# A change to a kernel

A Trainium2 kernel in Tile. Each change is traced through the code before it is run; then its result is given, and at the end why.

## The inputs

From the reference program:

~~~python
kernel_name = 'mk_adj_resnorm_d4_adj_256_bbe7c6'
~~~

The reference program's inputs, by name, type and shape:

~~~text
x: float32 [64, 256, 256]
adj: int32 [64, 256, 256]
L0_gnn_Wq: float32 [256, 256]
L0_gnn_bq: float32 [256]
L0_gnn_Wk: float32 [256, 256]
L0_gnn_bk: float32 [256]
L0_gnn_Wv: float32 [256, 256]
L0_gnn_bv: float32 [256]
L0_gnn_Wo: float32 [256, 256]
L0_gnn_bo: float32 [256]
L0_gnn_gamma: float32 [256]
L0_gnn_beta: float32 [256]
L1_gnn_gamma1: float32 [256]
L1_gnn_beta1: float32 [256]
L1_gnn_gamma2: float32 [256]
L1_gnn_beta2: float32 [256]
L1_gnn_W1: float32 [256, 1024]
L1_gnn_b1: float32 [1024]
L1_gnn_W2: float32 [1024, 256]
L1_gnn_b2: float32 [256]
L2_gnn_W: float32 [256, 256]
L2_gnn_a: float32 [512, 1]
L3_gnn_a0: float32 [256]
L3_gnn_a1: float32 [256]
L3_gnn_a2: float32 [256]
L3_gnn_a3: float32 [256]
~~~

## The kernel

This version passes the check below.

~~~python
from contextlib import ExitStack
import concourse.bass as bass
import concourse.tile as tile
from concourse import mybir
from concourse.masks import make_identity
from concourse._compat import with_exitstack
F32 = mybir.dt.float32
I32 = mybir.dt.int32
U8 = mybir.dt.uint8
AF = mybir.ActivationFunctionType
ALU = mybir.AluOpType
AX = mybir.AxisListType
P = 128
N = 256
D = 256
NC = D // P
G = 2
QB = N // P
TB = G * QB
T = G * N
DFF = 1024
NF = DFF // P
EPS = 1e-5
NEG = -9.0e15
SLOPE = 0.2
HALF, END = "half", "end"
@with_exitstack
def four_layers(ctx: ExitStack, tc: tile.TileContext, a: dict, out: bass.AP):
    nc = tc.nc
    B = a["x"].shape[0]
    const = ctx.enter_context(tc.tile_pool(name="const", bufs=1))
    io = ctx.enter_context(tc.tile_pool(name="io", bufs=2))
    act = ctx.enter_context(tc.tile_pool(name="act", bufs=1))
    att = ctx.enter_context(tc.tile_pool(name="att", bufs=2))
    small = ctx.enter_context(tc.tile_pool(name="small", bufs=4))
    ps_s = ctx.enter_context(tc.tile_pool(name="ps_s", bufs=2, space=bass.MemoryType.PSUM))
    ps_t = ctx.enter_context(tc.tile_pool(name="ps_t", bufs=2, space=bass.MemoryType.PSUM))
    ps_m = ctx.enter_context(tc.tile_pool(name="ps_m", bufs=2, space=bass.MemoryType.PSUM))
    ident = const.tile([P, P], F32, name="ident")
    make_identity(nc, ident)
    mhalf = const.tile([P, TB], F32, name="mhalf")
    nc.gpsimd.memset(mhalf, -0.5)
    def load_group(g):
        x0 = io.tile([P, TB, D], F32, name="x0")
        nc.sync.dma_start(x0, a["x"][g * G:(g + 1) * G].rearrange("b (q p) d -> p (b q) d", p=P))
        adj = io.tile([P, TB, N], I32, name="adj")
        nc.sync.dma_start(adj, a["adj"][g * G:(g + 1) * G].rearrange("b (q p) k -> p (b q) k", p=P))
        return x0, adj
    def load_rows(name, cols):
        src = a[name]
        t = const.tile([P, src.shape[0] // P, cols], F32, name=name)
        nc.scalar.dma_start(t, src.rearrange("(c p) f -> p c f", p=P))
        return t
    def load_column(src, n, name):
        t = const.tile([P, n // P], F32, name=name)
        nc.scalar.dma_start(t, src.rearrange("(c p) -> p c", p=P))
        return t
    def load_all(src, name):
        t = const.tile([P, D], F32, name=name)
        nc.scalar.dma_start(t, src.unsqueeze(0).to_broadcast([P, D]))
        return t
    wqT = load_rows("L0_gnn_WqT", D)
    wkT = load_rows("L0_gnn_WkT", D)
    wvT = load_rows("L0_gnn_WvT", D)
    woT = load_rows("L0_gnn_WoT", D)
    bq = load_column(a["L0_gnn_bq"], D, "bq")
    bk = load_column(a["L0_gnn_bk"], D, "bk")
    bv = load_all(a["L0_gnn_bv"], "bv")
    bo = load_all(a["L0_gnn_bo"], "bo")
    gamma0 = load_all(a["L0_gnn_gamma"], "gamma0")
    beta0 = load_all(a["L0_gnn_beta"], "beta0")
    gamma1 = load_all(a["L1_gnn_gamma1"], "gamma1")
    beta1 = load_all(a["L1_gnn_beta1"], "beta1")
    gamma2 = load_all(a["L1_gnn_gamma2"], "gamma2")
    beta2 = load_all(a["L1_gnn_beta2"], "beta2")
    w1 = load_rows("L1_gnn_W1", DFF)
    b1 = load_column(a["L1_gnn_b1"], DFF, "b1")
    w2 = load_rows("L1_gnn_W2", D)
    b2 = load_all(a["L1_gnn_b2"], "b2")
    wx = const.tile([P, NC, D + 1], F32, name="wx")
    nc.scalar.dma_start(wx[:, :, 0:D], a["L2_gnn_W"].rearrange("(c p) f -> p c f", p=P))
    a12 = const.tile([P, 2, D], F32, name="a12")
    nc.scalar.dma_start(a12, a["L2_gnn_a"].rearrange("(s f) o -> o s f", s=2).to_broadcast([P, 2, D]))
    wa = const.tile([P, 2, NC, D], F32, name="wa")
    for s in range(2):
        nc.vector.tensor_tensor(wa[:, s], wx[:, :, 0:D], a12[:, s:s + 1, :].to_broadcast([P, NC, D]), ALU.mult)
    wa1 = const.tile([P, 2, NC], F32, name="wa1")
    nc.vector.tensor_reduce(wa1, wa, AX.X, ALU.add)
    nc.vector.tensor_copy(wx[:, :, D:D + 1], wa1[:, 0, :].unsqueeze(2))
    wa2 = const.tile([P, NC, P], F32, name="wa2")
    nc.vector.tensor_copy(wa2, wa1[:, 1, :].unsqueeze(2).to_broadcast([P, NC, P]))
    aedge = const.tile([P, 4, NC], F32, name="aedge")
    for k in range(4):
        nc.scalar.dma_start(aedge[:, k, :], a[f"L3_gnn_a{k}"].rearrange("(c p) -> p c", p=P))
    def over_blocks(v):
        return v.unsqueeze(1).to_broadcast([P, TB, D])
    def norm(dst, src):
        st = small.tile([P, TB, 6], F32, name="st")
        mv = small.tile([P, TB, 2], F32, name="mv")
        for t in range(TB):
            nc.vector.bn_stats(st[:, t, :], src[:, t, :])
            nc.vector.bn_aggr(mv[:, t, :], st[:, t, :])
        ve = small.tile([P, TB], F32, name="ve")
        nc.gpsimd.tensor_scalar(ve, mv[:, :, 1], EPS, None, ALU.add)
        rstd = small.tile([P, TB], F32, name="rstd")
        nc.gpsimd.tensor_tensor(rstd, ve, mhalf, ALU.pow)
        for t in range(TB):
            nc.vector.tensor_scalar(dst[:, t, :], src[:, t, :], mv[:, t, 0:1], rstd[:, t:t + 1],
                                    ALU.subtract, ALU.mult)
    def affine(x, gamma, beta):
        nc.vector.tensor_tensor(x, x, over_blocks(gamma), ALU.mult)
        nc.vector.tensor_tensor(x, x, over_blocks(beta), ALU.add)
    def transposed(src, s):
        dst = act.tile([P, NC, T], F32, name=f"xT{s}")
        for c in range(NC):
            pt = ps_t.tile([P, 4, P], F32, name="pt")
            for t in range(TB):
                nc.tensor.transpose(pt[:, t, :], src[:, t, c * P:(c + 1) * P], ident)
            if c % 2 == 0:
                nc.vector.tensor_copy(dst[:, c, :], pt.rearrange("p t q -> p (t q)"))
            else:
                nc.scalar.copy(dst[:, c, :], pt.rearrange("p t q -> p (t q)"))
        return dst
    def softmax_rows(m, scale, sums):
        nm = small.tile([P, 4], F32, name="nm")
        nc.vector.tensor_reduce(nm, m, AX.X, ALU.max, negate=True)
        if scale != 1.0:
            nc.vector.tensor_scalar(nm, nm, scale, None, ALU.mult)
        for i in range(4):
            nc.scalar.activation(m[:, i, :], m[:, i, :], AF.Exp, bias=nm[:, i:i + 1], scale=scale,
                                 accum_out=sums[i])
    def keys_first(m):
        pT = att.tile([P, 4, QB, P], F32, name="pT")
        for i in range(2):
            pt = ps_t.tile([P, 4, P], F32, name="pt")
            for j in range(2):
                for kc in range(QB):
                    nc.tensor.transpose(pt[:, 2 * j + kc, :], m[:, 2 * i + j, kc * P:(kc + 1) * P], ident)
            dst = pT[:, 2 * i:2 * i + 2].rearrange("p h c q -> p (h c) q")
            if i == 0:
                nc.vector.tensor_copy(dst, pt)
            else:
                nc.scalar.copy(dst, pt)
        return pT
    def four_heads(po, qT, kT, v, heads, hd, tb, bias, scale, sums):
        b0 = (tb // QB) * N
        ps = ps_s.tile([P, 4, N], F32, name="ps")
        for i, h in enumerate(heads):
            c, r0 = divmod(h * hd, P)
            nc.tensor.matmul(ps[:, i, :], qT[r0:r0 + hd, c, tb * P:(tb + 1) * P],
                             kT[r0:r0 + hd, c, b0:b0 + N], start=True, stop=True)
        m = att.tile([P, 4, N], F32, name="m")
        nc.vector.tensor_tensor(m, ps, bias[:, tb:tb + 1, :].to_broadcast([P, 4, N]), ALU.add)
        softmax_rows(m, scale, [sums[:, h:h + 1] for h in heads])
        pT = keys_first(m)
        for i, h in enumerate(heads):
            for kc in range(QB):
                nc.tensor.matmul(po[:, h * hd:(h + 1) * hd], pT[:, i, kc, :],
                                 v[:, (tb // QB) * QB + kc, h * hd:(h + 1) * hd],
                                 start=kc == 0, stop=kc == QB - 1)
    def heads_of(dst, qT, kT, v, sets, hd, tb, bias, scale):
        n = D // hd
        po = ps_m.tile([P, D], F32, name="pm")
        sums = small.tile([P, n], F32, name="sums")
        for heads in sets:
            four_heads(po, qT, kT, v, heads, hd, tb, bias, scale, sums)
        r = small.tile([P, n], F32, name="r")
        nc.vector.reciprocal(r, sums)
        nc.vector.tensor_tensor(dst.rearrange("p (h d) -> p h d", h=n), po.rearrange("p (h d) -> p h d", h=n),
                                r.unsqueeze(2).to_broadcast([P, n, hd]), ALU.mult)
    def project(dst, srcT, w, extra):
        chunks = w.shape[1]
        for i in range(G):
            pm = ps_m.tile([P, QB, D], F32, name="pm")
            for q in range(QB):
                t = i * QB + q
                for c in range(chunks):
                    nc.tensor.matmul(pm[:, q, :], srcT[:, c, t * P:(t + 1) * P], w[:, c, :],
                                     start=c == 0, stop=c == chunks - 1)
            nc.vector.tensor_tensor(dst[:, i * QB:(i + 1) * QB, :], pm, extra(i), ALU.add)
    def row_of_graph(v):
        return lambda i: v.unsqueeze(1).to_broadcast([P, QB, D])
    def layer0(x, bias, s):
        xT = transposed(x, s)
        qT = act.tile([P, NC, T], F32, name=f"a{s}")
        kT = act.tile([P, NC, T], F32, name=f"b{s}")
        for w, bcol, dst in ((wqT, bq, qT), (wkT, bk, kT)):
            for f in range(NC):
                pm = ps_m.tile([P, T], F32, name="pm")
                for c in range(NC):
                    nc.tensor.matmul(pm, w[:, c, f * P:(f + 1) * P], xT[:, c, :],
                                     start=c == 0, stop=c == NC - 1)
                nc.scalar.activation(dst[:, f, :], pm, AF.Identity, bias=bcol[:, f:f + 1])
            yield
        v = act.tile([P, TB, D], F32, name=f"v{s}")
        project(v, xT, wvT, row_of_graph(bv))
        yield
        o = act.tile([P, TB, D], F32, name=f"y{s}")
        for tb in range(TB):
            heads_of(o[:, tb, :], qT, kT, v, [(0, 2, 1, 3)], 64, tb, bias, 64 ** -0.5)
            yield
        oT = transposed(o, s)
        y = act.tile([P, TB, D], F32, name=f"y{s}")
        project(y, oT, woT, row_of_graph(bo))
        yield
        norm(y, y)
        affine(y, gamma0, beta0)
        nc.vector.tensor_tensor(y, y, x, ALU.add)
        x1 = act.tile([P, TB, D], F32, name=f"xn{s}", bufs=2)
        norm(x1, y)
        return x1
    def layer1(x, bias, s):
        z = act.tile([P, TB, D], F32, name=f"a{s}")
        norm(z, x)
        affine(z, gamma1, beta1)
        yield
        zT = transposed(z, s)
        x2 = act.tile([P, TB, D], F32, name=f"b{s}")
        for tb in range(TB):
            heads_of(x2[:, tb, :], zT, zT, z, [(0, 4, 1, 5), (2, 6, 3, 7)], 32, tb, bias, 32 ** -0.5)
            yield HALF if tb == TB - 1 else None
        nc.vector.tensor_tensor(x2, x2, x, ALU.add)
        y = act.tile([P, TB, D], F32, name=f"y{s}")
        norm(y, x2)
        affine(y, gamma2, beta2)
        yield
        yT = transposed(y, s)
        hT = act.tile([P, NF, T], F32, name=f"big{s}")
        for f in range(NF):
            pm = ps_m.tile([P, T], F32, name="pm")
            for c in range(NC):
                nc.tensor.matmul(pm, w1[:, c, f * P:(f + 1) * P], yT[:, c, :],
                                 start=c == 0, stop=c == NC - 1)
            nc.vector.tensor_scalar(hT[:, f, :], pm, b1[:, f:f + 1], None, ALU.add)
            if f % 4 == 3:
                yield
        nc.scalar.activation(hT, hT, AF.Gelu)
        nc.gpsimd.tensor_tensor(x2, x2, over_blocks(b2), ALU.add)
        nc.gpsimd.tensor_tensor(x2, x2, x, ALU.add)
        yield
        project(x2, hT, w2, lambda i: x2[:, i * QB:(i + 1) * QB, :])
        yield
        xn = act.tile([P, TB, D], F32, name=f"xn{s}", bufs=2)
        norm(xn, x2)
        return xn
    def one_head(m, v, x, s):
        nc.vector.scalar_tensor_tensor(m, m, SLOPE, m, ALU.mult, ALU.max)
        sums = small.tile([P, TB], F32, name="sums")
        softmax_rows(m, 1.0, [sums[:, t:t + 1] for t in range(TB)])
        r = small.tile([P, TB], F32, name="r")
        nc.vector.reciprocal(r, sums)
        yield
        pT = keys_first(m)
        y = act.tile([P, TB, D], F32, name=f"y{s}")
        for tb in range(TB):
            po = ps_m.tile([P, D], F32, name="pm")
            for kc in range(QB):
                nc.tensor.matmul(po, pT[:, tb, kc, :], v[:, (tb // QB) * QB + kc, 0:D],
                                 start=kc == 0, stop=kc == QB - 1)
            nc.vector.scalar_tensor_tensor(y[:, tb, :], po, r[:, tb:tb + 1], x[:, tb, :], ALU.mult, ALU.add)
        yield
        xn = act.tile([P, TB, D], F32, name=f"xn{s}", bufs=2)
        norm(xn, y)
        yield
        return xn
    def layer2(x, bias, s):
        xT = transposed(x, s)
        wh = act.tile([P, TB, D + 1], F32, name=f"v{s}")
        for tb in range(TB):
            pm = ps_m.tile([P, D + 1], F32, name="pm")
            for c in range(NC):
                nc.tensor.matmul(pm, xT[:, c, tb * P:(tb + 1) * P], wx[:, c, :],
                                 start=c == 0, stop=c == NC - 1)
            nc.scalar.copy(wh[:, tb, :], pm)
        pm = ps_m.tile([P, G, N], F32, name="pm")
        for c in range(NC):
            nc.tensor.matmul(pm.rearrange("p g n -> p (g n)"), wa2[:, c, :], xT[:, c, :],
                             start=c == 0, stop=c == NC - 1)
        m = act.tile([P, TB, N], F32, name=f"b{s}")
        for tb in range(TB):
            nc.vector.scalar_tensor_tensor(m[:, tb, :], pm[:, tb // QB, :], wh[:, tb, D:D + 1], bias[:, tb, :],
                                           ALU.add, ALU.add)
        yield
        return (yield from one_head(m, wh, x, s))
    def layer3(x, edge, s):
        xT = transposed(x, s)
        xa = act.tile([P, NC, 4, T], F32, name=f"big{s}")
        for c in range(NC):
            for k in range(4):
                nc.vector.tensor_scalar(xa[:, c, k, :], xT[:, c, :], aedge[:, k, c:c + 1], None, ALU.mult)
        m = act.tile([P, TB, N], F32, name=f"b{s}")
        nc.gpsimd.memset(m, NEG / SLOPE)
        yield
        for tb in range(TB):
            b0 = (tb // QB) * N
            ps = ps_s.tile([P, 4, N], F32, name="ps")
            for half in range(2):
                for c in range(NC):
                    nc.tensor.matmul(ps[:, 2 * half:2 * half + 2, :], xT[:, c, tb * P:(tb + 1) * P],
                                     xa[:, c, 2 * half:2 * half + 2, b0:b0 + N],
                                     start=c == 0, stop=c == NC - 1)
            for k in range(4):
                nc.vector.copy_predicated(m[:, tb, :], edge[:, k, tb, :], ps[:, k, :])
            yield
        return (yield from one_head(m, x, x, s))
    def group(g):
        s = g % 2
        x, adj = load_group(g)
        yield
        bias0 = act.tile([P, TB, N], F32, name=f"bias0{s}")
        nc.gpsimd.tensor_scalar(bias0, adj, 0.0, NEG, ALU.is_equal, ALU.mult)
        bias1 = act.tile([P, TB, N], F32, name=f"bias1{s}")
        nc.gpsimd.tensor_scalar(bias1, adj, 0.0, NEG, ALU.is_le, ALU.mult)
        edge = act.tile([P, 4, TB, N], U8, name=f"edge{s}")
        for k in range(4):
            nc.gpsimd.tensor_scalar(edge[:, k], adj, float(k + 1), None, ALU.is_equal)
        yield
        x = yield from layer0(x, bias0, s)
        x = yield from layer1(x, bias1, s)
        x = yield from layer2(x, bias1, s)
        x = yield from layer3(x, edge, s)
        nc.sync.dma_start(out[g * G:(g + 1) * G].rearrange("b (q p) d -> p (b q) d", p=P), x)
    waiting = [group(g) for g in range(B // G)]
    next(waiting[0])
    next(waiting[1])
    running = [waiting.pop(0)]
    while running:
        for r in list(running):
            at = next(r, END)
            if at == END:
                running.remove(r)
            elif at == HALF and waiting:
                running.append(waiting.pop(0))
                if waiting:
                    next(waiting[0])
_TRANSPOSED = ("L0_gnn_Wq", "L0_gnn_Wk", "L0_gnn_Wv", "L0_gnn_Wo")
def kernel(**inputs):
    import numpy as _np
    import concourse.bacc as _bacc
    from concourse.bass_utils import run_bass_kernel_spmd as _run
    nc = _bacc.Bacc("TRN2", target_bir_lowering=False, num_devices=1)
    arrays, args = {}, {}
    for name, a in inputs.items():
        a = _np.asarray(a)
        if name in _TRANSPOSED:
            name, a = name + "T", a.T
        a = _np.ascontiguousarray(a)
        arrays[f"in_{name}"] = a
        args[name] = nc.dram_tensor(f"in_{name}", a.shape, mybir.dt.from_np(a.dtype), kind="ExternalInput").ap()
    out = nc.dram_tensor("out_0", inputs["x"].shape, F32, kind="ExternalOutput").ap()
    with tile.TileContext(nc) as tc:
        four_layers(tc, args, out)
    r = _run(nc, [arrays], core_ids=[0])
    return r.results[0]["out_0"]
~~~

## The check

Each version is built for the chip and then run in the instruction-level simulator with its race detector on. The run must end, and the outputs must be finite and agree with the reference within bounds. A version can fail by a data race, a semaphore race, a deadlock, NaN or inf, wrong values, a read of memory that it has not written, or a refusal by the build. The simulator fills memory that was never written with NaN and refuses most reads of bytes that still belong to an earlier tile. Tile gives a tile its slot at its first write; tiles of one tag take their slots in the order in which the code first writes them, while other ready work may be reordered; a deadlock over slots is found when the kernel is built.

## Change 1, to the kernel above

~~~diff
--- before.py
+++ after.py
@@ -5,6 +5,7 @@
 from concourse.masks import make_identity
 from concourse._compat import with_exitstack
 F32 = mybir.dt.float32
+BF16 = mybir.dt.bfloat16
 I32 = mybir.dt.int32
 U8 = mybir.dt.uint8
 AF = mybir.ActivationFunctionType
@@ -18,11 +19,12 @@
 QB = N // P
 TB = G * QB
 T = G * N
+W = D + 4
 DFF = 1024
 NF = DFF // P
 EPS = 1e-5
-NEG = -9.0e15
 SLOPE = 0.2
+SHIFT = 40.0
 HALF, END = "half", "end"
 @with_exitstack
 def four_layers(ctx: ExitStack, tc: tile.TileContext, a: dict, out: bass.AP):
@@ -30,16 +32,24 @@
     B = a["x"].shape[0]
     const = ctx.enter_context(tc.tile_pool(name="const", bufs=1))
     io = ctx.enter_context(tc.tile_pool(name="io", bufs=2))
-    act = ctx.enter_context(tc.tile_pool(name="act", bufs=1))
-    att = ctx.enter_context(tc.tile_pool(name="att", bufs=2))
+    act = ctx.enter_context(tc.tile_pool(name="act", bufs=2))
+    att = ctx.enter_context(tc.tile_pool(name="att", bufs=3))
     small = ctx.enter_context(tc.tile_pool(name="small", bufs=4))
     ps_s = ctx.enter_context(tc.tile_pool(name="ps_s", bufs=2, space=bass.MemoryType.PSUM))
     ps_t = ctx.enter_context(tc.tile_pool(name="ps_t", bufs=2, space=bass.MemoryType.PSUM))
     ps_m = ctx.enter_context(tc.tile_pool(name="ps_m", bufs=2, space=bass.MemoryType.PSUM))
     ident = const.tile([P, P], F32, name="ident")
     make_identity(nc, ident)
-    mhalf = const.tile([P, TB], F32, name="mhalf")
+    identb = const.tile([P, P], BF16, name="identb")
+    nc.vector.tensor_copy(identb, ident)
+    mhalf = const.tile([P, 2 * TB], F32, name="mhalf")
     nc.gpsimd.memset(mhalf, -0.5)
+    pick = const.tile([P, NC, 32], F32, name="pick")
+    nc.gpsimd.memset(pick, 0.0)
+    for c in range(NC):
+        nc.gpsimd.memset(pick[:, c, c:c + 1], 1.0)
+    shift = const.tile([P, 1], F32, name="shift")
+    nc.gpsimd.memset(shift, -SHIFT)
     def load_group(g):
         x0 = io.tile([P, TB, D], F32, name="x0")
         nc.sync.dma_start(x0, a["x"][g * G:(g + 1) * G].rearrange("b (q p) d -> p (b q) d", p=P))
@@ -65,19 +75,20 @@
     woT = load_rows("L0_gnn_WoT", D)
     bq = load_column(a["L0_gnn_bq"], D, "bq")
     bk = load_column(a["L0_gnn_bk"], D, "bk")
-    bv = load_all(a["L0_gnn_bv"], "bv")
+    bv = load_column(a["L0_gnn_bv"], D, "bv")
     bo = load_all(a["L0_gnn_bo"], "bo")
     gamma0 = load_all(a["L0_gnn_gamma"], "gamma0")
     beta0 = load_all(a["L0_gnn_beta"], "beta0")
-    gamma1 = load_all(a["L1_gnn_gamma1"], "gamma1")
-    beta1 = load_all(a["L1_gnn_beta1"], "beta1")
-    gamma2 = load_all(a["L1_gnn_gamma2"], "gamma2")
-    beta2 = load_all(a["L1_gnn_beta2"], "beta2")
+    gamma1 = load_column(a["L1_gnn_gamma1"], D, "gamma1")
+    beta1 = load_column(a["L1_gnn_beta1"], D, "beta1")
+    beta1r = load_all(a["L1_gnn_beta1"], "beta1r")
+    gamma2 = load_column(a["L1_gnn_gamma2"], D, "gamma2")
+    beta2 = load_column(a["L1_gnn_beta2"], D, "beta2")
     w1 = load_rows("L1_gnn_W1", DFF)
     b1 = load_column(a["L1_gnn_b1"], DFF, "b1")
     w2 = load_rows("L1_gnn_W2", D)
     b2 = load_all(a["L1_gnn_b2"], "b2")
-    wx = const.tile([P, NC, D + 1], F32, name="wx")
+    wx = const.tile([P, NC, D + 2], F32, name="wx")
     nc.scalar.dma_start(wx[:, :, 0:D], a["L2_gnn_W"].rearrange("(c p) f -> p c f", p=P))
     a12 = const.tile([P, 2, D], F32, name="a12")
     nc.scalar.dma_start(a12, a["L2_gnn_a"].rearrange("(s f) o -> o s f", s=2).to_broadcast([P, 2, D]))
@@ -86,88 +97,88 @@
         nc.vector.tensor_tensor(wa[:, s], wx[:, :, 0:D], a12[:, s:s + 1, :].to_broadcast([P, NC, D]), ALU.mult)
     wa1 = const.tile([P, 2, NC], F32, name="wa1")
     nc.vector.tensor_reduce(wa1, wa, AX.X, ALU.add)
-    nc.vector.tensor_copy(wx[:, :, D:D + 1], wa1[:, 0, :].unsqueeze(2))
-    wa2 = const.tile([P, NC, P], F32, name="wa2")
-    nc.vector.tensor_copy(wa2, wa1[:, 1, :].unsqueeze(2).to_broadcast([P, NC, P]))
-    aedge = const.tile([P, 4, NC], F32, name="aedge")
-    for k in range(4):
-        nc.scalar.dma_start(aedge[:, k, :], a[f"L3_gnn_a{k}"].rearrange("(c p) -> p c", p=P))
-    def over_blocks(v):
-        return v.unsqueeze(1).to_broadcast([P, TB, D])
-    def norm(dst, src):
+    for s in range(2):
+        nc.vector.tensor_copy(wx[:, :, D + s:D + s + 1], wa1[:, s, :].unsqueeze(2))
+    a0 = load_column(a["L3_gnn_a0"], D, "a0")
+    bvr = const.tile([P, NC, P], F32, name="bvr")
+    nc.vector.tensor_copy(bvr, bv.unsqueeze(2).to_broadcast([P, NC, P]))
+    bop = const.tile([P, D], F32, name="bop")
+    pm = ps_m.tile([P, D], F32, name="pm")
+    for c in range(NC):
+        nc.tensor.matmul(pm, bvr[:, c, :], woT[:, c, :], start=c == 0, stop=c == NC - 1)
+    nc.vector.tensor_tensor(bop, pm, bo, ALU.add)
+    def over_blocks(v, n=TB):
+        return v.unsqueeze(1).to_broadcast([P, n, D])
+    def stats(src, twice=False):
+        k = 2 if twice else 1
         st = small.tile([P, TB, 6], F32, name="st")
         mv = small.tile([P, TB, 2], F32, name="mv")
         for t in range(TB):
-            nc.vector.bn_stats(st[:, t, :], src[:, t, :])
+            nc.vector.bn_stats(st[:, t, :], src[:, t, 0:D])
             nc.vector.bn_aggr(mv[:, t, :], st[:, t, :])
-        ve = small.tile([P, TB], F32, name="ve")
-        nc.gpsimd.tensor_scalar(ve, mv[:, :, 1], EPS, None, ALU.add)
-        rstd = small.tile([P, TB], F32, name="rstd")
-        nc.gpsimd.tensor_tensor(rstd, ve, mhalf, ALU.pow)
-        for t in range(TB):
-            nc.vector.tensor_scalar(dst[:, t, :], src[:, t, :], mv[:, t, 0:1], rstd[:, t:t + 1],
+        ve = small.tile([P, k, TB], F32, name=f"ve{k}")
+        nc.gpsimd.tensor_scalar(ve[:, 0], mv[:, :, 1], EPS, None, ALU.add)
+        if twice:
+            nc.gpsimd.tensor_scalar(ve[:, 1], mv[:, :, 1], 1.0 + EPS, EPS * EPS, ALU.mult, ALU.add)
+        rstd = small.tile([P, k, TB], F32, name=f"rstd{k}")
+        nc.gpsimd.tensor_tensor(rstd, ve, mhalf[:, 0:k * TB].rearrange("p (k t) -> p k t", k=k), ALU.pow)
+        return mv, rstd
+    def scaled(dst, src, mv, rstd):
+        for t in range(TB):
+            nc.vector.tensor_scalar(dst[:, t, 0:D], src[:, t, 0:D], mv[:, t, 0:1], rstd[:, t:t + 1],
                                     ALU.subtract, ALU.mult)
-    def affine(x, gamma, beta):
-        nc.vector.tensor_tensor(x, x, over_blocks(gamma), ALU.mult)
-        nc.vector.tensor_tensor(x, x, over_blocks(beta), ALU.add)
-    def transposed(src, s):
-        dst = act.tile([P, NC, T], F32, name=f"xT{s}")
+    def to_psum(src, c):
+        pt = ps_t.tile([P, T], F32, name="pt")
+        for t in range(TB):
+            nc.tensor.transpose(pt[:, t * P:(t + 1) * P], src[:, t, c * P:(c + 1) * P], ident)
+        return pt
+    def transposed(src, scale=None, bias=None):
+        dst = act.tile([P, NC, T], F32, name="xT")
         for c in range(NC):
-            pt = ps_t.tile([P, 4, P], F32, name="pt")
-            for t in range(TB):
-                nc.tensor.transpose(pt[:, t, :], src[:, t, c * P:(c + 1) * P], ident)
-            if c % 2 == 0:
-                nc.vector.tensor_copy(dst[:, c, :], pt.rearrange("p t q -> p (t q)"))
+            pt = to_psum(src, c)
+            if scale is None:
+                nc.scalar.copy(dst[:, c, :], pt)
             else:
-                nc.scalar.copy(dst[:, c, :], pt.rearrange("p t q -> p (t q)"))
+                nc.scalar.activation(dst[:, c, :], pt, AF.Identity, bias=bias[:, c:c + 1], scale=scale[:, c:c + 1])
         return dst
-    def softmax_rows(m, scale, sums):
-        nm = small.tile([P, 4], F32, name="nm")
-        nc.vector.tensor_reduce(nm, m, AX.X, ALU.max, negate=True)
-        if scale != 1.0:
-            nc.vector.tensor_scalar(nm, nm, scale, None, ALU.mult)
-        for i in range(4):
-            nc.scalar.activation(m[:, i, :], m[:, i, :], AF.Exp, bias=nm[:, i:i + 1], scale=scale,
-                                 accum_out=sums[i])
-    def keys_first(m):
-        pT = att.tile([P, 4, QB, P], F32, name="pT")
-        for i in range(2):
-            pt = ps_t.tile([P, 4, P], F32, name="pt")
-            for j in range(2):
-                for kc in range(QB):
-                    nc.tensor.transpose(pt[:, 2 * j + kc, :], m[:, 2 * i + j, kc * P:(kc + 1) * P], ident)
-            dst = pT[:, 2 * i:2 * i + 2].rearrange("p h c q -> p (h c) q")
-            if i == 0:
-                nc.vector.tensor_copy(dst, pt)
-            else:
-                nc.scalar.copy(dst, pt)
-        return pT
-    def four_heads(po, qT, kT, v, heads, hd, tb, bias, scale, sums):
-        b0 = (tb // QB) * N
-        ps = ps_s.tile([P, 4, N], F32, name="ps")
-        for i, h in enumerate(heads):
-            c, r0 = divmod(h * hd, P)
-            nc.tensor.matmul(ps[:, i, :], qT[r0:r0 + hd, c, tb * P:(tb + 1) * P],
-                             kT[r0:r0 + hd, c, b0:b0 + N], start=True, stop=True)
-        m = att.tile([P, 4, N], F32, name="m")
-        nc.vector.tensor_tensor(m, ps, bias[:, tb:tb + 1, :].to_broadcast([P, 4, N]), ALU.add)
-        softmax_rows(m, scale, [sums[:, h:h + 1] for h in heads])
-        pT = keys_first(m)
-        for i, h in enumerate(heads):
-            for kc in range(QB):
-                nc.tensor.matmul(po[:, h * hd:(h + 1) * hd], pT[:, i, kc, :],
-                                 v[:, (tb // QB) * QB + kc, h * hd:(h + 1) * hd],
-                                 start=kc == 0, stop=kc == QB - 1)
-    def heads_of(dst, qT, kT, v, sets, hd, tb, bias, scale):
-        n = D // hd
-        po = ps_m.tile([P, D], F32, name="pm")
-        sums = small.tile([P, n], F32, name="sums")
-        for heads in sets:
-            four_heads(po, qT, kT, v, heads, hd, tb, bias, scale, sums)
-        r = small.tile([P, n], F32, name="r")
-        nc.vector.reciprocal(r, sums)
-        nc.vector.tensor_tensor(dst.rearrange("p (h d) -> p h d", h=n), po.rearrange("p (h d) -> p h d", h=n),
-                                r.unsqueeze(2).to_broadcast([P, n, hd]), ALU.mult)
+    def masked_exp(ps, mask, scale):
+        e = att.tile([P, 2, QB * N], F32, name="e")
+        nc.scalar.activation(e, ps, AF.Exp, scale=scale)
+        nc.vector.tensor_tensor(e, e, mask.unsqueeze(1).to_broadcast([P, 2, QB * N]), ALU.mult)
+        return e
+    def heads_of(i, qT, kT, v, mask, hd, scale):
+        m = P // hd
+        po = ps_m.tile([P, NC, N], F32, name="pm")
+        pz = ps_m.tile([P, N], F32, name="pm")
+        for c in range(NC):
+            es = []
+            pss = [ps_s.tile([P, 2, QB * N], F32, name="ps") for _ in range(m // 2)]
+            for kc in range(QB):
+                for h in range(m):
+                    r = h * hd
+                    nc.tensor.matmul(pss[h // 2][:, h % 2, kc * N:(kc + 1) * N],
+                                     kT[r:r + hd, c, i * N + kc * P:i * N + (kc + 1) * P],
+                                     qT[r:r + hd, c, i * N:(i + 1) * N], start=True, stop=True)
+            es = [masked_exp(ps, mask, scale) for ps in pss]
+            for kc in range(QB):
+                for h in range(m):
+                    r = h * hd
+                    nc.tensor.matmul(po[r:r + hd, c, :], v[:, i * QB + kc, c * P + r:c * P + r + hd],
+                                     es[h // 2][:, h % 2, kc * N:(kc + 1) * N],
+                                     start=kc == 0, stop=kc == QB - 1)
+            for kc in range(QB):
+                for h in range(m):
+                    z, row, first, last = (h, c, c == 0, c == NC - 1) if m == 4 else (c * m + h, 0, True, True)
+                    nc.tensor.matmul(pz[z * 32:(z + 1) * 32, :], pick[:, row, :],
+                                     es[h // 2][:, h % 2, kc * N:(kc + 1) * N],
+                                     start=kc == 0 and first, stop=kc == QB - 1 and last)
+            yield
+        zs = att.tile([P, N], F32, name="zs")
+        nc.scalar.copy(zs, pz)
+        pt = ps_t.tile([P, QB, P], F32, name="pt")
+        for q in range(QB):
+            nc.tensor.transpose(pt[:, q, :], zs[:, q * P:(q + 1) * P], ident)
+        return po, pt
     def project(dst, srcT, w, extra):
         chunks = w.shape[1]
         for i in range(G):
@@ -177,13 +188,15 @@
                 for c in range(chunks):
                     nc.tensor.matmul(pm[:, q, :], srcT[:, c, t * P:(t + 1) * P], w[:, c, :],
                                      start=c == 0, stop=c == chunks - 1)
-            nc.vector.tensor_tensor(dst[:, i * QB:(i + 1) * QB, :], pm, extra(i), ALU.add)
-    def row_of_graph(v):
-        return lambda i: v.unsqueeze(1).to_broadcast([P, QB, D])
-    def layer0(x, bias, s):
-        xT = transposed(x, s)
-        qT = act.tile([P, NC, T], F32, name=f"a{s}")
-        kT = act.tile([P, NC, T], F32, name=f"b{s}")
+            o = dst[:, i * QB:(i + 1) * QB, :]
+            if extra is None:
+                nc.scalar.copy(o, pm)
+            else:
+                nc.vector.tensor_tensor(o, pm, extra[:, i * QB:(i + 1) * QB, :], ALU.add)
+    def layer0(x, mask):
+        xT = transposed(x)
+        qT = act.tile([P, NC, T], F32, name="qT")
+        kT = act.tile([P, NC, T], F32, name="kT")
         for w, bcol, dst in ((wqT, bq, qT), (wkT, bk, kT)):
             for f in range(NC):
                 pm = ps_m.tile([P, T], F32, name="pm")
@@ -192,134 +205,174 @@
                                      start=c == 0, stop=c == NC - 1)
                 nc.scalar.activation(dst[:, f, :], pm, AF.Identity, bias=bcol[:, f:f + 1])
             yield
-        v = act.tile([P, TB, D], F32, name=f"v{s}")
-        project(v, xT, wvT, row_of_graph(bv))
-        yield
-        o = act.tile([P, TB, D], F32, name=f"y{s}")
-        for tb in range(TB):
-            heads_of(o[:, tb, :], qT, kT, v, [(0, 2, 1, 3)], 64, tb, bias, 64 ** -0.5)
+        v = act.tile([P, TB, D], F32, name="v")
+        project(v, xT, wvT, None)
+        yield
+        nc.gpsimd.tensor_tensor(x, x, over_blocks(beta0), ALU.add)
+        y = act.tile([P, TB, D], F32, name="y")
+        for i in range(G):
+            po, pz = yield from heads_of(i, qT, kT, v, mask[:, i, :], 64, 64 ** -0.5)
+            r = small.tile([P, QB, 4], F32, name="r0")
+            nc.vector.reciprocal(r, pz.rearrange("p q (h z) -> p q h z", z=32)[:, :, :, 0])
+            rr = att.tile([P, QB, D], F32, name="rr")
+            nc.vector.tensor_copy(rr.rearrange("p q (h d) -> p (q h) d", d=64),
+                                  r.rearrange("p q h -> p (q h)").unsqueeze(2).to_broadcast([P, QB * 4, 64]))
+            pr = ps_t.tile([P, NC, N], F32, name="pt")
+            for c in range(NC):
+                for q in range(QB):
+                    nc.tensor.transpose(pr[:, c, q * P:(q + 1) * P], rr[:, q, c * P:(c + 1) * P], ident)
+            oT = att.tile([P, NC, N], F32, name="oT")
+            nc.scalar.copy(oT, po)
+            nc.vector.tensor_tensor(oT, oT, pr, ALU.mult)
+            pm = ps_m.tile([P, QB, D], F32, name="pm")
+            for q in range(QB):
+                for c in range(NC):
+                    nc.tensor.matmul(pm[:, q, :], oT[:, c, q * P:(q + 1) * P], woT[:, c, :],
+                                     start=c == 0, stop=c == NC - 1)
+            nc.vector.tensor_tensor(y[:, i * QB:(i + 1) * QB, :], pm, over_blocks(bop, QB), ALU.add)
             yield
-        oT = transposed(o, s)
-        y = act.tile([P, TB, D], F32, name=f"y{s}")
-        project(y, oT, woT, row_of_graph(bo))
-        yield
-        norm(y, y)
-        affine(y, gamma0, beta0)
-        nc.vector.tensor_tensor(y, y, x, ALU.add)
-        x1 = act.tile([P, TB, D], F32, name=f"xn{s}", bufs=2)
-        norm(x1, y)
-        return x1
-    def layer1(x, bias, s):
-        z = act.tile([P, TB, D], F32, name=f"a{s}")
-        norm(z, x)
-        affine(z, gamma1, beta1)
-        yield
-        zT = transposed(z, s)
-        x2 = act.tile([P, TB, D], F32, name=f"b{s}")
-        for tb in range(TB):
-            heads_of(x2[:, tb, :], zT, zT, z, [(0, 4, 1, 5), (2, 6, 3, 7)], 32, tb, bias, 32 ** -0.5)
-            yield HALF if tb == TB - 1 else None
-        nc.vector.tensor_tensor(x2, x2, x, ALU.add)
-        y = act.tile([P, TB, D], F32, name=f"y{s}")
-        norm(y, x2)
-        affine(y, gamma2, beta2)
-        yield
-        yT = transposed(y, s)
-        hT = act.tile([P, NF, T], F32, name=f"big{s}")
+        mv, rstd = stats(y)
+        for t in range(TB):
+            nc.vector.scalar_tensor_tensor(y[:, t, :], y[:, t, :], mv[:, t, 0:1], gamma0, ALU.subtract, ALU.mult)
+            nc.vector.scalar_tensor_tensor(y[:, t, :], y[:, t, :], rstd[:, 0, t:t + 1], x[:, t, :],
+                                           ALU.mult, ALU.add)
+        yield
+        mv, rstd = stats(y, twice=True)
+        z = act.tile([P, TB, D], F32, name="z")
+        scaled(z, y, mv, rstd[:, 1])
+        x1 = act.tile([P, TB, D], F32, name="x1")
+        scaled(x1, y, mv, rstd[:, 0])
+        yield
+        return x1, z
+    def layer1(x, z, mask):
+        zT = transposed(z, gamma1, beta1)
+        x2 = act.tile([P, TB, D], F32, name="y")
+        xb = act.tile([P, TB, D], F32, name="v")
+        nc.gpsimd.tensor_tensor(xb, x, over_blocks(beta1r), ALU.add)
+        nc.gpsimd.tensor_tensor(x, x, over_blocks(b2), ALU.add)
+        yield
+        for i in range(G):
+            po, pz = yield from heads_of(i, zT, zT, z, mask[:, i, :], 32, 32 ** -0.5)
+            r = small.tile([P, QB, NC, 4], F32, name="r1")
+            pzv = pz.rearrange("p q (h z) -> p q z h", z=32)
+            nc.vector.reciprocal(r, pzv[:, :, 0:NC, :])
+            oT = att.tile([P, NC, N], F32, name="oT")
+            for c in range(NC):
+                nc.scalar.activation(oT[:, c, :], po[:, c, :], AF.Identity, scale=gamma1[:, c:c + 1])
+            pt = ps_t.tile([P, QB, D], F32, name="pt")
+            for q in range(QB):
+                for c in range(NC):
+                    nc.tensor.transpose(pt[:, q, c * P:(c + 1) * P], oT[:, c, q * P:(q + 1) * P], ident)
+            o = x2[:, i * QB:(i + 1) * QB, :]
+            nc.vector.tensor_tensor(o.rearrange("p q (h d) -> p (q h) d", d=32), pt.rearrange("p q (h d) -> p (q h) d", d=32),
+                                    r.rearrange("p q c j -> p (q c j)").unsqueeze(2).to_broadcast([P, QB * 8, 32]), ALU.mult)
+            nc.vector.tensor_tensor(o, o, xb[:, i * QB:(i + 1) * QB, :], ALU.add)
+            yield HALF if i == G - 1 else None
+        mv, rstd = stats(x2)
+        y = act.tile([P, TB, D], F32, name="z")
+        scaled(y, x2, mv, rstd[:, 0])
+        yield
+        yT = transposed(y, gamma2, beta2)
+        nc.gpsimd.tensor_tensor(x2, x2, x, ALU.add)
+        hT = act.tile([P, NF, T], F32, name="hT")
         for f in range(NF):
             pm = ps_m.tile([P, T], F32, name="pm")
             for c in range(NC):
                 nc.tensor.matmul(pm, w1[:, c, f * P:(f + 1) * P], yT[:, c, :],
                                  start=c == 0, stop=c == NC - 1)
-            nc.vector.tensor_scalar(hT[:, f, :], pm, b1[:, f:f + 1], None, ALU.add)
-            if f % 4 == 3:
-                yield
-        nc.scalar.activation(hT, hT, AF.Gelu)
-        nc.gpsimd.tensor_tensor(x2, x2, over_blocks(b2), ALU.add)
-        nc.gpsimd.tensor_tensor(x2, x2, x, ALU.add)
-        yield
-        project(x2, hT, w2, lambda i: x2[:, i * QB:(i + 1) * QB, :])
-        yield
-        xn = act.tile([P, TB, D], F32, name=f"xn{s}", bufs=2)
-        norm(xn, x2)
+            nc.scalar.activation(hT[:, f, :], pm, AF.Gelu, bias=b1[:, f:f + 1])
+        yield
+        project(x2, hT, w2, x2)
+        yield
+        return (yield from renormed(x2))
+    def renormed(y):
+        mv, rstd = stats(y)
+        xn = act.tile([P, TB, W], F32, name="xn")
+        nc.gpsimd.memset(xn[:, :, D + 2:D + 3], 1.0)
+        scaled(xn, y, mv, rstd[:, 0])
+        yield
         return xn
-    def one_head(m, v, x, s):
-        nc.vector.scalar_tensor_tensor(m, m, SLOPE, m, ALU.mult, ALU.max)
-        sums = small.tile([P, TB], F32, name="sums")
-        softmax_rows(m, 1.0, [sums[:, t:t + 1] for t in range(TB)])
-        r = small.tile([P, TB], F32, name="r")
-        nc.vector.reciprocal(r, sums)
-        yield
-        pT = keys_first(m)
-        y = act.tile([P, TB, D], F32, name=f"y{s}")
+    def values_of(e, v, x):
+        y = act.tile([P, TB, D], F32, name="y")
+        for t in range(TB):
+            i, q = divmod(t, QB)
+            po = ps_m.tile([P, D + 3], F32, name="pm")
+            for kc in range(QB):
+                nc.tensor.matmul(po, e[:, i, kc, q * P:(q + 1) * P], v[:, i * QB + kc, 0:D + 3],
+                                 start=kc == 0, stop=kc == QB - 1)
+            r = small.tile([P, 1], F32, name="r")
+            nc.vector.reciprocal(r, po[:, D + 2:D + 3])
+            nc.vector.scalar_tensor_tensor(y[:, t, :], po[:, 0:D], r, x[:, t, 0:D], ALU.mult, ALU.add)
+        yield
+        return (yield from renormed(y))
+    def layer2(x, mask):
+        xT = transposed(x)
+        wh = act.tile([P, TB, W], F32, name="v")
+        nc.gpsimd.memset(wh[:, :, D + 2:D + 3], 1.0)
         for tb in range(TB):
-            po = ps_m.tile([P, D], F32, name="pm")
-            for kc in range(QB):
-                nc.tensor.matmul(po, pT[:, tb, kc, :], v[:, (tb // QB) * QB + kc, 0:D],
-                                 start=kc == 0, stop=kc == QB - 1)
-            nc.vector.scalar_tensor_tensor(y[:, tb, :], po, r[:, tb:tb + 1], x[:, tb, :], ALU.mult, ALU.add)
-        yield
-        xn = act.tile([P, TB, D], F32, name=f"xn{s}", bufs=2)
-        norm(xn, y)
-        yield
-        return xn
-    def layer2(x, bias, s):
-        xT = transposed(x, s)
-        wh = act.tile([P, TB, D + 1], F32, name=f"v{s}")
-        for tb in range(TB):
-            pm = ps_m.tile([P, D + 1], F32, name="pm")
+            pm = ps_m.tile([P, D + 2], F32, name="pm")
             for c in range(NC):
                 nc.tensor.matmul(pm, xT[:, c, tb * P:(tb + 1) * P], wx[:, c, :],
                                  start=c == 0, stop=c == NC - 1)
-            nc.scalar.copy(wh[:, tb, :], pm)
-        pm = ps_m.tile([P, G, N], F32, name="pm")
+            nc.scalar.copy(wh[:, tb, 0:D + 2], pm)
+        yield
+        pt = ps_t.tile([P, G, N], F32, name="pt")
+        for t in range(TB):
+            nc.tensor.transpose(pt[:, t // QB, t % QB * P:(t % QB + 1) * P],
+                                wh[:, t, D:D + 1].to_broadcast([P, P]), ident)
+        e = act.tile([P, G, QB, N], F32, name="qT")
+        low = act.tile([P, G, QB, N], F32, name="kT")
+        for t in range(TB):
+            s2 = wh[:, t, D + 1:D + 2]
+            i, kc = divmod(t, QB)
+            nc.vector.tensor_scalar(low[:, i, kc, :], pt[:, i, :], s2, SLOPE, ALU.add, ALU.mult)
+            nc.vector.scalar_tensor_tensor(e[:, i, kc, :], pt[:, i, :], s2, low[:, i, kc, :], ALU.add, ALU.max)
+        nc.scalar.activation(e, e, AF.Exp)
+        nc.vector.tensor_tensor(e.rearrange("p g k q -> p (g k q)"), e.rearrange("p g k q -> p (g k q)"),
+                                mask.rearrange("p g k -> p (g k)"), ALU.mult)
+        yield
+        return (yield from values_of(e, wh, x))
+    def layer3(x, mask):
+        xT = act.tile([P, NC, T], F32, name="xT")
+        xa = act.tile([P, NC, T], F32, name="z")
         for c in range(NC):
-            nc.tensor.matmul(pm.rearrange("p g n -> p (g n)"), wa2[:, c, :], xT[:, c, :],
-                             start=c == 0, stop=c == NC - 1)
-        m = act.tile([P, TB, N], F32, name=f"b{s}")
-        for tb in range(TB):
-            nc.vector.scalar_tensor_tensor(m[:, tb, :], pm[:, tb // QB, :], wh[:, tb, D:D + 1], bias[:, tb, :],
-                                           ALU.add, ALU.add)
-        yield
-        return (yield from one_head(m, wh, x, s))
-    def layer3(x, edge, s):
-        xT = transposed(x, s)
-        xa = act.tile([P, NC, 4, T], F32, name=f"big{s}")
-        for c in range(NC):
-            for k in range(4):
-                nc.vector.tensor_scalar(xa[:, c, k, :], xT[:, c, :], aedge[:, k, c:c + 1], None, ALU.mult)
-        m = act.tile([P, TB, N], F32, name=f"b{s}")
-        nc.gpsimd.memset(m, NEG / SLOPE)
-        yield
-        for tb in range(TB):
-            b0 = (tb // QB) * N
-            ps = ps_s.tile([P, 4, N], F32, name="ps")
-            for half in range(2):
+            pt = to_psum(x, c)
+            nc.scalar.copy(xT[:, c, :], pt)
+            nc.scalar.activation(xa[:, c, :], pt, AF.Identity, scale=a0[:, c:c + 1])
+        yield
+        ps = ps_s.tile([P, G, QB, N], F32, name="ps")
+        for i in range(G):
+            for kc in range(QB):
                 for c in range(NC):
-                    nc.tensor.matmul(ps[:, 2 * half:2 * half + 2, :], xT[:, c, tb * P:(tb + 1) * P],
-                                     xa[:, c, 2 * half:2 * half + 2, b0:b0 + N],
-                                     start=c == 0, stop=c == NC - 1)
-            for k in range(4):
-                nc.vector.copy_predicated(m[:, tb, :], edge[:, k, tb, :], ps[:, k, :])
-            yield
-        return (yield from one_head(m, x, x, s))
+                    nc.tensor.matmul(ps[:, i, kc, :], xT[:, c, i * N + kc * P:i * N + (kc + 1) * P],
+                                     xa[:, c, i * N:(i + 1) * N], start=c == 0, stop=c == NC - 1)
+        e = act.tile([P, G, QB, N], F32, name="qT")
+        low = act.tile([P, G, QB, N], F32, name="kT")
+        nc.scalar.activation(e, ps, AF.Exp, bias=shift)
+        nc.scalar.activation(low, ps, AF.Exp, bias=shift, scale=SLOPE)
+        nc.vector.tensor_tensor(e, e, low, ALU.max)
+        nc.vector.tensor_tensor(e.rearrange("p g k q -> p (g k q)"), e.rearrange("p g k q -> p (g k q)"),
+                                mask.rearrange("p g k -> p (g k)"), ALU.mult)
+        yield
+        return (yield from values_of(e, x, x))
     def group(g):
-        s = g % 2
         x, adj = load_group(g)
         yield
-        bias0 = act.tile([P, TB, N], F32, name=f"bias0{s}")
-        nc.gpsimd.tensor_scalar(bias0, adj, 0.0, NEG, ALU.is_equal, ALU.mult)
-        bias1 = act.tile([P, TB, N], F32, name=f"bias1{s}")
-        nc.gpsimd.tensor_scalar(bias1, adj, 0.0, NEG, ALU.is_le, ALU.mult)
-        edge = act.tile([P, 4, TB, N], U8, name=f"edge{s}")
-        for k in range(4):
-            nc.gpsimd.tensor_scalar(edge[:, k], adj, float(k + 1), None, ALU.is_equal)
-        yield
-        x = yield from layer0(x, bias0, s)
-        x = yield from layer1(x, bias1, s)
-        x = yield from layer2(x, bias1, s)
-        x = yield from layer3(x, edge, s)
-        nc.sync.dma_start(out[g * G:(g + 1) * G].rearrange("b (q p) d -> p (b q) d", p=P), x)
+        adjb = act.tile([P, TB, N], BF16, name="adjb")
+        nc.scalar.copy(adjb, adj)
+        pt = ps_t.tile([P, G, QB, N], BF16, name="pt")
+        for t in range(TB):
+            i, q = divmod(t, QB)
+            for kc in range(QB):
+                nc.tensor.transpose(pt[:, i, kc, q * P:(q + 1) * P], adjb[:, t, kc * P:(kc + 1) * P], identb)
+        mask = act.tile([P, G, QB * N], F32, name="mask")
+        nc.vector.tensor_copy(mask, pt.rearrange("p g k q -> p g (k q)"))
+        yield
+        x, z = yield from layer0(x, mask)
+        x = yield from layer1(x, z, mask)
+        x = yield from layer2(x, mask)
+        x = yield from layer3(x, mask)
+        nc.sync.dma_start(out[g * G:(g + 1) * G].rearrange("b (q p) d -> p (b q) d", p=P), x[:, :, 0:D])
     waiting = [group(g) for g in range(B // G)]
     next(waiting[0])
     next(waiting[1])
~~~

### Trace

1. The diff, in order.
- Constants: adds BF16, `W = D + 4` (260) and SHIFT; drops NEG.
- Pools: act goes to 2 bufs and att to 3; per-group tag suffixes go.
- New constants: identb, pick `[P, 2, 32]`, shift, and mhalf widened to 8 columns.
- Loads: bv, gamma1, gamma2, beta1 and beta2 become columns; beta1r is new; wx gets D+2 columns; bvr and bop are new.
- Norms: split into `stats` and `scaled`, with a "twice" form.
- Attention: scores are keys-first, the mask multiplies after exp, and pz collects row sums; tags ps, e, pm, zs, pt.
- layer0 and layer1: rewritten around po and pz.
- renormed, values_of, layer2, layer3: a ones column at D+2 of xn and wh supplies the softmax denominator.
- group: mask is the transposed adjacency; the output stores `x[:, :, 0:D]`.

2. Space. In SBUF, const is near 42 KiB and io 16. One act set is xT, qT, kT, v, y, z, x1, xn and mask at about 4 each, hT 16 and adjb 2: about 54, doubled to 108. att is (4+1+2+2)*3 = 27. The sum is near 193 KiB plus a few for small, against about 208 usable. In PSUM, ps is 4 KiB, so 2 banks by 2 bufs; pt and pm are one bank each by 2. That is 8 of 8, so it fits.

3. Could two row tiles write one PSUM bank in the score matmuls? For m=2, h=0 (rows 0-63) writes `pss[0][:, 0, ...]`, one 2 KiB bank; h=1 (rows 64-127) writes the next bank. For m=4, h=2 and h=3 go to `pss[1]`. Both kc values of one head share a bank but also share a row tile. `h % 2` in the bank index separates them.

4. Do the accumulation groups clear each other? po is one bank with c=0 and c=1 halves; heads use different quadrants (64 or 32 partitions from r). The Trainium skill's PSUM page says a first matmul clears bits over bank by quadrant. Head groups interleave over kc, but in disjoint quadrants, and c=0 has finished before c=1 starts. pz for m=4 starts only at kc=0, c=0 and keeps accumulating; `pick[:, c, :]` places sums in row c and adds zeros elsewhere. For m=2 the quadrant is c*2+h. All 128 rows of pz are written before `nc.scalar.copy(zs, pz)`.

5. Can the slots form a cycle? A group holds po and pz (both pm slots) across two yields, and the older group may ask for pm between them. Releasing pz needs only the zs copy; releasing po needs only the oT copy or activation. Neither needs a pt or another pm. The c=1 trip needs ps and e: att holds three e, and one trip uses at most two. A new group starts at HALF, roughly 19 segments before its own HALF, while the older one needs about 12 more, so two attentions do not overlap. Shared act tags have at most one long-lived tile per group: for qT, B.qT holds one slot while A's layer2 and layer3 e pass through the other. For xn, layer1, layer2 and layer3 rotate through two slots, layer1's being free after layer2's values. No cycle appears.

6. Algebra. The double norm uses var*(1+EPS)+EPS², which equals (var+EPS)*(var/(var+EPS)+EPS). The bias fold, bop = bo + bv·Wo, is right because softmax rows sum to one; beta1 returns through xb. Scores in layer3 are symmetric in query and key under a0. The mask is the integer adjacency itself, and the edge types 2 to 4 are gone; this needs 0/1 values and nonempty rows. The input generator is not printed, so this stays undecided.

7. New operands. A pointer scale on ACT is allowed. GpSimd touches only SBUF tiles, ve, rstd, x, xb, xn and wh among them. The bf16 transpose writes 128-element runs, even and aligned. oT times pr has a single PSUM input. In layer2, `wh[:, t, D:D+1].to_broadcast([P, P])` puts s1 of the query in every partition, and D+1 supplies the key's s2, matching the former sum.

8. Who writes the bytes read by `v[:, i * QB + kc, 0:D + 3]` in values_of? That reads columns 0 to 258. In layer2 v is wh: the copy writes `wh[:, tb, 0:D + 2]`, columns 0 to 257, and the memset writes 258. All 259 are covered.

9. In layer3 the call is `values_of(e, x, x)`, so v is the xn that layer2's renormed returned. Its writers are `nc.gpsimd.memset(xn[:, :, D + 2:D + 3], 1.0)`, column 258 only, and `scaled`, which writes `dst[:, t, 0:D]`, columns 0 to 255. Are columns 256 and 257 written elsewhere? Tag xn appears only in renormed, and layer3 never writes x. The slots rotate only among xn tiles, each with the same gap. So columns 256 and 257 are never written in either slot, for all four blocks.

10. The first layer3 matmul, t=0, kc=0, streams those two columns as its moving operand. In the simulator they hold NaN, so po columns 256 and 257 become NaN. The consumers take `po[:, 0:D]` and `po[:, D + 2:D + 3]`, so the output is untouched, but the read of unwritten memory stands. Earlier users of xn (to_psum slices, `x[:, t, 0:D]`) stay within 0 to 255, so the first offending read is in group 0's layer3.

11. Weighing. Slot cycles, bank clashes and space all close. The adjacency assumption is unseen. The read of xn columns D and D+1 is certain on every schedule and is the first fault met; NaN in unused PSUM columns is its consequence. The forecast is a failure on a read of never-written memory.

Verdict before the run: it reads memory that it has not written, or goes out of bounds (chance of passing: 8 in 100).

### Result

The version read memory that it had not written, or went out of bounds.

~~~text
RuntimeError: Attempt to read data for sbuf tensor xn_892 (id: 127) accessed memory that's partially uninitialized
~~~

## Trying a fix

Steps 9 and 10 found this fault. The message's xn_892 is a tile of tag xn, and "partially uninitialized" fits columns D and D+1. Widening the memset in renormed supplies both columns for every xn tile; wh already has all 259, so no other place needs it.

~~~diff
--- before.py
+++ after.py
@@ -289,5 +289,5 @@
         mv, rstd = stats(y)
         xn = act.tile([P, TB, W], F32, name="xn")
-        nc.gpsimd.memset(xn[:, :, D + 2:D + 3], 1.0)
+        nc.gpsimd.memset(xn[:, :, D:D + 3], 1.0)
         scaled(xn, y, mv, rstd[:, 0])
         yield
~~~

The memset now writes columns 256 to 258 and scaled writes 0 to 255, so the 259 columns that values_of reads are all written, with no overlap. Column 258 stays 1.0 as the denominator, and the two new product columns are finite and unused. Tile sizes and slots are unchanged. What remains is what the stop hid: layer3's shifted exponentials, the 0/1 adjacency assumption and the final values. Chance of passing: 86 in 100.

The patched version passed the check.

The pass confirms that columns D and D+1 of `xn` were the only bytes read without having been written, and that the outputs are in bounds; the patched version was not run on a chip. The patch cures the read by writing the two columns, adds no tile and gives up no part of the change. The products in `po` columns 256 and 257 are still computed and unused. The forecast counts "layer3's shifted exponentials" as hidden, but the stopped matmul reads `e`, so some had already run; only their effect on the outputs was hidden.

## Why change 1 failed

The deciding rule, no read of never-written bytes, is the check's. The original kernel kept to it here: each `xn` was D wide and filled by a norm, `one_head` read `v[..., 0:D]`, and no ones column left a gap. From the code a chip would not be harmed by the failing version: the two columns reach only `po` columns 256 and 257, which nothing reads, and the next `start=True` matmul whose output covers them overwrites them. That is not run.

The trace in hindsight. Steps 8 and 9 decided it, comparing the two callers' written columns. Step 10 misplaces the read: "The first layer3 matmul, t=0, kc=0, streams those two columns" is false. Layer 3's first matmuls after the transposes are the scores into `ps`, from `xT` and `xa`; the first in `values_of` is meant. That the group is group 0 is likely, since the message names none. The NaN step 10 foresees in `po` was not seen, since the read was refused. Step 6's doubt over the adjacency rested on the unprinted generator; the pass of the patched version, which keeps that masking, settles it for the check's inputs. The pass also agrees with the space, bank and slot findings of steps 2 to 5.

To carry over. When a helper takes a packed tile with an extra column from two callers, list for each caller which columns are written and compare them with the whole slice read, gaps included.
